# A change to a kernel

A Trainium2 kernel in Tile for eight cores. Each change is traced through the code before it is run; then its result is given, and at the end why.

## The inputs

From the reference program:

~~~python
kernel_name = 'mk_sandwich_d1_jaxref_r8_66b27e'
_drawn_inputs = setup_float32
def setup_float32(seed: int=0):
    np.random.seed(seed)
    _w = jnp.asarray
    def _L0_attn_setup():
        import jax, jax.numpy as jnp
        import numpy as np
        H = 16
        HD = 64
        W = 128
        G = 32
        EPS = 1e-06
        NEG = -1e+30
        key = jax.random.key(0)
        ks = jax.random.split(key, 7)
        B, S, D = (1, 1024, 128)
        inner = H * HD
        s = 0.02
        return {'x': jax.random.normal(ks[0], (B, S, D), jnp.float32), 'norm_w': jnp.ones((D,), jnp.float32), 'w_q': jax.random.normal(ks[1], (D, inner), jnp.float32) * s, 'w_k': jax.random.normal(ks[2], (D, inner), jnp.float32) * s, 'w_v': jax.random.normal(ks[3], (D, inner), jnp.float32) * s, 'w_out': jax.random.normal(ks[4], (inner, D), jnp.float32) * s, 'scorer_w': jax.random.normal(ks[5], (D, 1), jnp.float32) * s, 'scorer_b': jnp.zeros((1,), jnp.float32)}
    _L0_attn_in = _L0_attn_setup()
    def _L0_ffn_setup():
        import jax, jax.numpy as jnp
        import numpy as np
        NUM_EXPERTS = 8
        CAPACITY = 80
        key = jax.random.key(0)
        ks = jax.random.split(key, 5)
        D, E, F = (128, NUM_EXPERTS, 512)
        inputs = jax.random.normal(ks[0], (2, 256, D), dtype=jnp.float32)
        gate_w = jax.random.normal(ks[1], (D, E), dtype=jnp.float32) * 0.02
        gate_b = jnp.zeros((E,), dtype=jnp.float32)
        w1 = jax.random.normal(ks[2], (E, D, F), dtype=jnp.float32) * 0.02
        b1 = jnp.zeros((E, F), dtype=jnp.float32)
        w2 = jax.random.normal(ks[3], (E, F, D), dtype=jnp.float32) * 0.02
        b2 = jnp.zeros((E, D), dtype=jnp.float32)
        return {'inputs': inputs, 'gate_w': gate_w, 'gate_b': gate_b, 'w1': w1, 'b1': b1, 'w2': w2, 'b2': b2}
    _L0_ffn_in = _L0_ffn_setup()
    _d = {'L0_attn_x': _L0_attn_in['x'], 'L0_attn_norm_w': _L0_attn_in['norm_w'], 'L0_attn_w_q': _L0_attn_in['w_q'], 'L0_attn_w_k': _L0_attn_in['w_k'], 'L0_attn_w_v': _L0_attn_in['w_v'], 'L0_attn_w_out': _L0_attn_in['w_out'], 'L0_attn_scorer_w': _L0_attn_in['scorer_w'], 'L0_attn_scorer_b': _L0_attn_in['scorer_b'], 'L0_ffn_gate_w': _L0_ffn_in['gate_w'], 'L0_ffn_gate_b': _L0_ffn_in['gate_b'], 'L0_ffn_w1': _L0_ffn_in['w1'], 'L0_ffn_b1': _L0_ffn_in['b1'], 'L0_ffn_w2': _L0_ffn_in['w2'], 'L0_ffn_b2': _L0_ffn_in['b2']}
    _x0 = _d['L0_attn_x']
    _d['L0_attn_x'] = jax.random.normal(jax.random.fold_in(jax.random.key(0), 1), (1, 2048, 128), dtype=_x0.dtype)
    del _x0
    return _d
def setup_float32(seed=0):
    import zlib
    import numpy as np
    out = dict(_drawn_inputs(seed))
    spreads = {'L0_attn_norm_w': (1.0, 0.2),
     'L0_ffn_gate_b': (0.0, 0.1),
     'L0_ffn_b1': (0.0, 0.1),
     'L0_ffn_b2': (0.0, 0.1)}
    factors = {'L0_attn_w_q': 3.087, 'L0_attn_w_k': 3.775}
    for name, (base, spread) in spreads.items():
        noise = np.random.default_rng([zlib.crc32(name.encode()), seed]).standard_normal(out[name].shape)
        drawn = base * np.exp(spread * noise) if base else spread * noise
        out[name] = jnp.asarray(drawn.astype(out[name].dtype))
    for name, factor in factors.items():
        out[name] = (out[name] * factor).astype(out[name].dtype)
    return out
def setup_inputs():
    return {k: jnp.asarray(v).astype(jnp.bfloat16) for k, v in setup_float32(0).items()}
~~~

## The kernel

This version passes the check below.

~~~python
import concourse.bass as bass
from concourse import mybir
F32 = mybir.dt.float32
F16 = mybir.dt.float16
BF = mybir.dt.bfloat16
I32 = mybir.dt.int32
ALU = mybir.AluOpType
ACTF = mybir.ActivationFunctionType
AX = mybir.AxisListType
GROUPS = [list(range(8))]
NEG = -1.0e30
TINY = 1.1754943508222875e-38
def input_shard_spec():
    return {"L0_attn_x": (None, ("core_a", "core_b", "hbm"), None)}
def kernel(tc, ins, outs):
    nc = tc.nc
    v, s, g, pe, sp = nc.vector, nc.scalar, nc.gpsimd, nc.tensor, nc.sync
    x = ins["L0_attn_x"][0]
    out = outs[0]
    with tc.sbuf_pool(name="sb", bufs=1) as sb, \
         tc.psum_pool(name="pa", bufs=3) as pa, \
         tc.psum_pool(name="pb", bufs=2) as pb, \
         tc.manual_schedule(engines={mybir.EngineType.PE, mybir.EngineType.Activation, mybir.EngineType.DVE}):
        def T(shape, dt, name):
            return sb.tile(shape, dt, name=name)
        def PA(shape, dt=F32):
            return pa.tile(shape, dt, name="A", tag="A")
        def PB(shape, dt=F32):
            return pb.tile(shape, dt, name="B", tag="B")
        def mm(o_, l_, r_, start, stop=True):
            return pe.matmul(o_, lhsT=l_, rhs=r_, start=start, stop=stop, skip_group_check=True)
        xp = T([128, 2, 128], BF, "xp")
        sp.dma_start(out=xp[:], in_=x.rearrange("(p t) d -> p t d", t=2))
        nwc = T([128, 1], BF, "nwc")
        nwr = T([128, 128], BF, "nwr")
        swr = T([128, 128], BF, "swr")
        s.dma_start(out=nwr[:], in_=ins["L0_attn_norm_w"][:].unsqueeze(0).to_broadcast([128, 128]))
        sp.dma_start(out=swr[:], in_=ins["L0_attn_scorer_w"][:, :].rearrange("d o -> o d").to_broadcast([128, 128]))
        s.dma_start(out=nwc[:], in_=ins["L0_attn_norm_w"][:].unsqueeze(1))
        s.preload_act_table_set("natural_log_exp_and_others")
        gw = T([128, 8], BF, "gw")
        sp.dma_start(out=gw[:], in_=ins["L0_ffn_gate_w"][:, :])
        wk = T([128, 1024], BF, "wk")
        wq = T([128, 1024], BF, "wq")
        wv = T([128, 1024], BF, "wv")
        sp.dma_start(out=wk[:], in_=ins["L0_attn_w_k"][:, :])
        s.dma_start(out=wq[:], in_=ins["L0_attn_w_q"][:, :])
        sp.dma_start(out=wv[:], in_=ins["L0_attn_w_v"][:, :])
        gbr = T([128, 8], BF, "gbr")
        wob = T([128, 8, 128], BF, "wob")
        sp.dma_start(out=wob[:], in_=ins["L0_attn_w_out"][:, :].rearrange("(c p) d -> p c d", p=128))
        sp.dma_start(out=gbr[:], in_=ins["L0_ffn_gate_b"][:].unsqueeze(0).to_broadcast([128, 8]))
        b1 = T([128, 512], BF, "b1")
        b2 = T([80, 8, 128], BF, "b2")
        w1 = T([128, 8, 512], BF, "w1")
        w2 = T([128, 8, 4, 128], BF, "w2")
        eps5 = T([128, 1], F32, "eps5")
        g.memset(eps5[:], 1e-5)
        eps11 = T([128, 1], F32, "eps11")
        g.memset(eps11[:], 1e-11)
        warm_r = T([128, 512], F16, "warm_r")
        v.memset(warm_r[:], 0.0)
        one32 = T([128, 128], F32, "one32")
        v.memset(one32[:], 1.0)
        negt = T([128, 256], F32, "negt")
        v.memset(negt[:], -TINY)
        oneh = T([128, 128], F16, "oneh")
        v.memset(oneh[:], 1.0)
        oneb = T([128, 128], BF, "oneb")
        g.memset(oneb[:], 1.0)
        cand = T([16, 2, 66], F32, "cand")
        v.memset(cand[:], 0.0)
        kgbd = T([128, 8, 64], F16, "kgbd")
        v.memset(kgbd[:], 0.0)
        vg = T([128, 4, 65], F16, "vg")
        id32 = T([128, 128], F32, "id32")
        g.affine_select(out=id32[:], in_=one32[:], compare_op=ALU.is_equal, fill=0.0, base=0,
                        pattern=[[1, 128]], channel_multiplier=-1)
        idb = T([128, 128], BF, "idb")
        g.tensor_copy(out=idb[:], in_=id32[:])
        idh = T([128, 128], F16, "idh")
        g.tensor_copy(out=idh[:], in_=id32[:])
        tie = T([128, 2, 256], F32, "tie")
        for t in range(2):
            g.affine_select(out=tie[:, t], in_=negt[:], compare_op=ALU.is_gt, fill=0.0, base=t,
                            pattern=[[-1, 2], [-2, 128]], channel_multiplier=2)
        bias2 = T([128, 1], F32, "bias2")
        g.memset(bias2[:], 2.0)
        def iota32(shape, pattern, base, cm, name, dt=F32):
            t = T(shape, I32, name + "_i")
            g.iota(t[:], pattern=pattern, base=base, channel_multiplier=cm)
            f = T(shape, dt, name)
            g.tensor_copy(out=f[:], in_=t[:])
            return f
        z16 = T([128, 2, 129], F16, "z16")
        li_ = T([128, 2], I32, "li_")
        g.iota(li_[:], pattern=[[1, 2]], base=0, channel_multiplier=2)
        g.tensor_copy(out=z16[:, :, 128], in_=li_[:])
        slot4 = iota32([128, 4, 32], [[0, 4], [1, 32]], 0, 0, "slot4")
        pid_i = T([1, 1], I32, "pid_i")
        wp = PA([128, 512])
        for _ in range(8):
            mm(wp[:], warm_r[:, 0:128], warm_r[:], True)
        def rsqrt(dst, src, scale, bias, name):
            ln = T([128, 2], F32, name)
            s.activation(out=ln[:], in_=src, func=ACTF.Ln, scale=scale, bias=bias)
            s.activation(out=dst, in_=ln[:], func=ACTF.Exp, scale=-0.5)
            return ln
        def stats(src, name):
            st = T([128, 2, 6], F32, name + "_st")
            mv = T([128, 2, 2], F32, name + "_mv")
            for t in range(2):
                v.bn_stats(out=st[:, t], in_=src[:, t])
            for t in range(2):
                v.bn_aggr(out=mv[:, t], in_=st[:, t])
            return mv
        xTp = PA([128, 256], BF)
        for t in range(2):
            pe.transpose(xTp[:, t * 128:(t + 1) * 128], in_=xp[:, t], identity=idb[:])
        mvx = stats(xp, "xp")
        rz = T([128, 2], F32, "rz")
        rsqrt(rz[:], mvx[:, :, 1], 1.0 + 1e-6, eps11[:, 0:1], "lnz")
        rx = T([128, 2], F32, "rx")
        rsqrt(rx[:], mvx[:, :, 1], 1.0, eps5[:, 0:1], "lnrx")
        ws = T([128, 128], F32, "ws")
        v.tensor_tensor(out=ws[:], in0=nwr[:], in1=swr[:], op=ALU.mult)
        nmr = T([128, 2], F32, "nmr")
        jk = [T([128, 256], F32, "jk0"), T([128, 256], F32, "jk1")]
        dot = T([128, 2], F32, "dot")
        for t in range(2):
            v.scalar_tensor_tensor(out=jk[t][:, 0:128], in0=xp[:, t], scalar=mvx[:, t, 0:1], in1=ws[:], op0=ALU.subtract,
                                   op1=ALU.mult, accum_out=dot[:, t:t + 1])
            if t == 0:
                v.scalar_tensor_tensor(out=nmr[:], in0=mvx[:, :, 0], scalar=-1.0, in1=rz[:], op0=ALU.mult, op1=ALU.mult)
        sc = T([128, 2], F32, "sc")
        v.tensor_tensor(out=sc[:], in0=dot[:], in1=rz[:], op=ALU.mult)
        for t in range(2):
            s.activation(out=z16[:, t, 0:128], in_=xp[:, t], func=ACTF.Identity, scale=rz[:, t:t + 1], bias=nmr[:, t:t + 1])
        nw32 = T([128, 1], F32, "nw32")
        v.tensor_copy(out=nw32[:], in_=nwc[:])
        rp1 = PB([128, 256])
        for t in range(2):
            pe.transpose(rp1[:, t * 128:(t + 1) * 128], in_=sc[:, t:t + 1].to_broadcast([128, 128]), identity=id32[:])
        hTp = PB([128, 256], F16)
        for t in range(2):
            pe.transpose(hTp[:, t * 128:(t + 1) * 128], in_=z16[:, t, 0:128], identity=idh[:])
        hT = T([128, 256], F16, "hT")
        gw32 = T([128, 8], F32, "gw32")
        g.tensor_copy(out=gw32[:], in_=gw[:])
        s.activation(out=hT[:].rearrange("d (p t) -> d t p", t=2), in_=hTp[:].rearrange("d (t p) -> d t p", t=2),
                     func=ACTF.Copy, scale=nw32[:, 0:1])
        xT = T([128, 256], BF, "xT")
        s.copy(out=xT[:], in_=xTp[:])
        def ranks(rp, col, name):
            rk = T([128, 2], F32, name)
            for b in range(2):
                rk_i = v.scalar_tensor_tensor(out=jk[b][:].rearrange("p (t q) -> p t q", t=2), in0=rp, scalar=col(b),
                                              in1=tie[:, b].rearrange("p (t q) -> p t q", t=2), op0=ALU.subtract,
                                              op1=ALU.is_gt, accum_out=rk[:, b:b + 1])
            ranks.last = rk_i
            return rk
        pid = g.partition_id()
        g.store(pid_i[0:1, 0:1], pid)
        for _ in range(2):
            mm(wp[:], warm_r[:, 0:128], warm_r[:], True)
        rk1 = ranks(rp1[:].rearrange("p (t q) -> p t q", t=2), lambda b: sc[:, b:b + 1], "rk1")
        oh1 = T([128, 2, 32], F16, "oh1")
        v.tensor_tensor(out=oh1[:], in0=slot4[:, 0].unsqueeze(1).to_broadcast([128, 2, 32]), in1=rk1[:].unsqueeze(2).to_broadcast([128, 2, 32]), op=ALU.is_equal)
        oh1s = T([128, 2, 32], F32, "oh1s")
        v.tensor_tensor(out=oh1s[:], in0=slot4[:, 0].unsqueeze(1).to_broadcast([128, 2, 32]), in1=rk1[:].unsqueeze(2).to_broadcast([128, 2, 32]), op=ALU.is_equal)
        kT = T([128, 8, 256], F16, "kT")
        qT = T([128, 8, 256], F16, "qT")
        va = T([128, 2, 16, 65], F16, "va")
        g.memset(va[:, :, :, 64:65], 1.0)
        zero32 = T([128, 128], F32, "zero32")
        g.memset(zero32[:], 0.0)
        cmask = T([128, 128], BF, "cmask")
        g.affine_select(out=cmask[:], in_=zero32[:], compare_op=ALU.is_ge, fill=NEG,
                        base=0, pattern=[[1, 128]], channel_multiplier=-1)
        cm4 = cmask[:].unsqueeze(1).to_broadcast([128, 4, 128])
        PT = T([128, 2, 2, 2, 512], F16, "PT")
        def project(wt, dst, c4, *evac):
            p = PA([128, 4, 256])
            for c in range(4):
                cc_ = c4 * 4 + c
                mm(p[:, c], wt[:, cc_ * 128:(cc_ + 1) * 128], hT[:], c % 2 == 0)
            n_ = 4 // len(evac)
            es_ = [f(out=dst[:, c4 * 4 + n_ * i:c4 * 4 + n_ * i + n_], in_=p[:, n_ * i:n_ * i + n_]) for i, f in enumerate(evac)]
            if len(es_) == 2:
                tc.declare_no_dep(es_[1].ins, es_[0].ins, reason="separate banks")
        sps = {}
        def score_mm(hf, w):
            p = PA([128, 2, 512])
            sps[hf, w] = p
            for par in range(2):
                mm(p[:, par].rearrange("p (c q) -> p c q", c=4), idb[:], cm4, True, False)
            for c in range(4):
                cc_ = hf * 4 + c
                for par in range(2):
                    sl = slice(64 * par, 64 * par + 64)
                    mm(p[:, par, c * 128:(c + 1) * 128], kT[sl, cc_, w * 128:(w + 1) * 128],
                       qT[sl, cc_, w * 128:(w + 1) * 128], False)
        def score_exp(hf, w):
            s.activation(out=PT[:, w, hf], in_=sps[hf, w][:], func=ACTF.Exp, scale=0.125, bias=bias2[:, 0:1])
        vps = {}
        def value_mm(w):
            p = PA([128, 1024])
            vps[w] = p
            for c in range(2):
                mm(p[:, c * 512:(c + 1) * 512], hT[:, w * 128:(w + 1) * 128], wv[:, c * 512:(c + 1) * 512], True)
        def value_evac(w, c0, c1, evac):
            evac(out=va[:, w, c0:c1, 0:64], in_=vps[w][:].rearrange("p (h d) -> p h d", h=16)[:, c0:c1])
        project(wk, kT, 0, s.copy)
        project(wq, qT, 0, v.tensor_copy, s.copy)
        cpt = PB([128, 512])
        cp = cpt[0:16, 0:260].rearrange("p (b f) -> p b f", b=2)
        n = 0
        for b in range(2):
            for t in range(2):
                mm(cp[:, b, 0:129], oh1[:, t].rearrange("p (s b) -> p b s", b=2)[:, b], z16[:, t], n == 0, t == 1)
                n += 1
        for b in range(2):
            for t in range(2):
                mm(cp[:, b, 129:130], oh1s[:, t].rearrange("p (s b) -> p b s", b=2)[:, b], sc[:, t:t + 1], False, t == 1)
        for t in range(2):
            mm(cpt[:, 320:352], sc[:, t:t + 1].to_broadcast([128, 128]), oh1s[:, t], False, t == 1)
        gpp = PB([128, 3, 8])
        mm(gpp[:, 2], oneb[:], gw[:], True)
        for t in range(2):
            mm(gpp[:, t], xT[:, t * 128:(t + 1) * 128], gw[:], False)
        v.tensor_copy(out=cand[:].bitcast(F16)[:, :, 0:129], in_=cp[:, :, 0:129])
        v.tensor_copy(out=cand[:, :, 65:66], in_=cp[:, :, 129:130])
        candr = T([128, 32], F32, "candr")
        v.tensor_copy(out=candr[:], in_=cpt[:, 320:352])
        evs = T([128, 2, 66], F32, "evs")
        evr = T([128, 8, 32], F32, "evr")
        with tc.collective(replica_groups=GROUPS, shared_outs=[evs[:], evr[:]], sems=1) as cc:
            (recv,) = cc.sems
            inc = cc.remote_dma_broadcast_einops(evs[:].rearrange("p a b -> p (a b)"), cand[:].rearrange("p a b -> p (a b)"),
                                                 remote_sem=recv, repeat="R p f -> S (R p) f")
            inc += cc.remote_dma_broadcast_einops(evr[:], candr[:], remote_sem=recv, repeat="R p f -> S p R f")
            trig = [i for i in nc.cur_bb.bb.instructions if i.engine == mybir.EngineType.Pool][-1]
            cc.wait_inc(recv, inc, acquire=[evs[:], evr[:]])
        sg = T([128, 8], F32, "sg")
        v.tensor_copy(out=sg[:], in_=gpp[:, 2])
        nX8 = T([128, 2, 8], F32, "nX8")
        for t in range(2):
            v.scalar_tensor_tensor(out=nX8[:, t], in0=sg[:], scalar=mvx[:, t, 0:1], in1=gpp[:, t], op0=ALU.mult, op1=ALU.subtract)
        pid_f = T([1, 1], F32, "pid_f")
        v.tensor_copy(out=pid_f[:], in_=pid_i[:])
        project(wk, kT, 1, v.tensor_copy)
        project(wq, qT, 1, s.copy)
        score_mm(0, 0)
        score_exp(0, 0)
        pidp = PB([128, 1])
        mm(pidp[:], one32[0:1, :], pid_f[:], True)
        own = T([128, 1], F32, "own")
        v.tensor_copy(out=own[:], in_=pidp[:])
        with tc.issue_after(trig):
            pc_i = T([128, 1], I32, "pc_i")
            g.iota(pc_i[:], pattern=[[0, 1]], base=0, channel_multiplier=1)
            sb_i = T([128, 1], I32, "sb_i")
            v.tensor_scalar(out=sb_i[:], in0=pc_i[:], scalar1=4, scalar2=8, op0=ALU.arith_shift_right, op1=ALU.arith_shift_left)
            sb_f = T([128, 1], F32, "sb_f")
            v.tensor_copy(out=sb_f[:], in_=sb_i[:])
            rel = T([128, 1], F32, "rel")
            v.scalar_tensor_tensor(out=rel[:], in0=own[:], scalar=-256.0, in1=sb_f[:], op0=ALU.mult, op1=ALU.add)
            posq = iota32([128, 256], [[1, 256]], 0, 0, "posq")
            g.memset(vg[:, :, 64:65], 1.0)
            ev = evs[:].bitcast(F16)
            rows = evr[:].rearrange("p r (q b) -> p b (r q)", b=2)
            rk2 = ranks(rows, lambda b: evs[:, b, 65:66], "rk2")
            rank2_i = ranks.last
            score_mm(0, 1)
            score_exp(0, 1)
            value_mm(0)
            oh2 = T([128, 2, 4, 32], F16, "oh2")
            v.tensor_tensor(out=oh2[:].rearrange("p b j k -> p b (j k)"),
                            in0=slot4[:].rearrange("p j k -> p (j k)").unsqueeze(1).to_broadcast([128, 2, 128]),
                            in1=rk2[:].unsqueeze(2).to_broadcast([128, 2, 128]), op=ALU.is_equal)
            gi = T([128, 2], F16, "gi")
            v.tensor_scalar(out=gi[:], in0=ev[:, :, 128], scalar1=rel[:, 0:1], scalar2=None, op0=ALU.add)
            score_mm(1, 0)
            score_exp(1, 0)
            hgp = PB([128, 33])
            for b in range(2):
                mm(hgp[:, 0:32], ev[:, b, 0:128], oh2[:, b, 0], b == 0, b == 1)
            for b in range(2):
                mm(hgp[:, 32:33], oh2[:, b].rearrange("p j k -> p (j k)"), gi[:, b:b + 1], False, b == 1)
            value_evac(0, 0, 4, v.tensor_copy)
            score_mm(1, 1)
            score_exp(1, 1)
            hg = T([128, 32], F16, "hg")
            v.tensor_scalar(out=hg[:], in0=hgp[:, 0:32], scalar1=nw32[:, 0:1], scalar2=None, op0=ALU.mult)
            gic = T([128, 1], F32, "gic")
            v.tensor_copy(out=gic[:], in_=hgp[:, 32:33])
            gmask = T([128, 256], BF, "gmask")
            v.tensor_scalar(out=gmask[:], in0=posq[:], scalar1=gic[:, 0:1], scalar2=NEG, op0=ALU.is_lt, op1=ALU.mult)
            value_evac(0, 4, 8, v.tensor_copy)
            kgp = PB([128, 8, 32])
            for c in range(8):
                mm(kgp[:, c], wk[:, c * 128:(c + 1) * 128], hg[:], c == 0)
            vgp = PB([128, 4, 64])
            wv4 = wv[:].rearrange("p (a g b d) -> p a b g d", a=2, g=4, b=2)
            for j in range(4):
                mm(vgp[32 * j:32 * j + 32], hg[:], wv4[:, j // 2, j % 2], True)
            v.tensor_copy(out=kgbd[0:64, :, 0:32], in_=kgp[0:64])
            v.tensor_copy(out=kgbd[64:128, :, 32:64], in_=kgp[64:128])
            PG = T([128, 4, 256], F16, "PG")
            gm2 = gmask[:].unsqueeze(1).to_broadcast([128, 2, 256])
            pgp = PA([128, 4, 256])
            for hf in range(2):
                mm(pgp[:, 2 * hf:2 * hf + 2], idb[:], gm2, True, False)
            for gg in range(4):
                for k in range(2):
                    mm(pgp[64 * k:64 * k + 64, gg], kgbd[:, gg + 4 * k], qT[:, gg + 4 * k], False)
            for w in range(2):
                sl = slice(w * 128, w * 128 + 128)
                s.activation(out=PG[:, :, sl], in_=pgp[:, :, sl], func=ACTF.Exp, scale=0.125, bias=bias2[:, 0:1])
            v.tensor_copy(out=vg[:, :, 0:64], in_=vgp[:])
            value_evac(0, 8, 16, v.tensor_copy)
            value_mm(1)
            value_evac(1, 0, 16, s.copy)
            o16 = T([128, 2, 1024], F16, "o16")
            rl = T([128, 2, 4, 4], F32, "rl")
            oT = T([128, 8, 256], F16, "oT")
            pvt = {}
            pva = {}
            def pv_local(hf, w):
                if (hf, w) == (1, 0):
                    pvt[hf, w] = [PB([128, 260]), PB([128, 260])]
                else:
                    p = pva[hf, w] = PA([128, 2, 512])
                    pvt[hf, w] = [p[:, 0], p[:, 1]]
                for k in range(2):
                    for gg in range(4):
                        mm(pvt[hf, w][k][:, gg * 65:gg * 65 + 65], PT[:, w, hf, k, gg * 128:gg * 128 + 128], va[:, w, 8 * hf + 2 * gg + k], gg == 0, False)
            def pv_global(hf, w):
                for gg in range(4):
                    for k in range(2):
                        j = 2 * hf + k
                        sl = slice(32 * j, 32 * j + 32)
                        mm(pvt[hf, w][k][:, gg * 65:gg * 65 + 65], PG[sl, gg, w * 128:(w + 1) * 128], vg[sl, gg], False)
            def parts(hf, w):
                o_ = o16[:, w, hf * 512:(hf + 1) * 512].rearrange("p (g k d) -> p k g d", g=4, k=2)
                r_ = rl[:, w, hf * 2:hf * 2 + 2]
                if (hf, w) == (1, 0):
                    for k in range(2):
                        yield pvt[hf, w][k][:].rearrange("p (g d) -> p g d", g=4), r_[:, k], o_[:, k]
                else:
                    pv = pva[hf, w][:, :, 0:260].rearrange("p k (g d) -> p k g d", g=4)
                    yield pv, r_, o_
            def recip(hf, w):
                for pv, r_, o_ in parts(hf, w):
                    v.reciprocal(out=r_, in_=pv[..., 64])
            def normalise(hf, w):
                for pv, r_, o_ in parts(hf, w):
                    v.tensor_tensor(out=o_, in0=pv[..., 0:64], in1=r_.unsqueeze(len(r_.shape)).to_broadcast(list(o_.shape)), op=ALU.mult)
            def flip(hf, w, evac):
                if len(evac) == 2:
                    tp = PA([128, 2, 1024], F16)[:, :, 0:256].rearrange("p a (c q) -> p a c q", c=2)
                    for c in range(4):
                        cc_ = hf * 4 + c
                        pe.transpose(tp[:, c // 2, c % 2], in_=o16[:, w, cc_ * 128:(cc_ + 1) * 128], identity=idh[:])
                    es_ = [f(out=oT[:, hf * 4 + 2 * i:hf * 4 + 2 * i + 2, w * 128:(w + 1) * 128], in_=tp[:, i]) for i, f in enumerate(evac)]
                    tc.declare_no_dep(es_[1].ins, es_[0].ins, reason="separate banks")
                    return
                tp = (PA if (hf, w) == (0, 0) else PB)([128, 4, 128], F16)
                for c in range(4):
                    cc_ = hf * 4 + c
                    pe.transpose(tp[:, c], in_=o16[:, w, cc_ * 128:(cc_ + 1) * 128], identity=idh[:])
                evac[0](out=oT[:, hf * 4:hf * 4 + 4, w * 128:(w + 1) * 128], in_=tp[:])
            xc = T([128, 2, 128], F32, "xc")
            for t in range(2):
                g.tensor_scalar(out=xc[:, t], in0=xp[:, t], scalar1=mvx[:, t, 0:1], scalar2=None, op0=ALU.subtract)
            lnx = T([128, 2, 128], F32, "lnx")
            for t in range(2):
                g.tensor_scalar(out=lnx[:, t], in0=xc[:, t], scalar1=rx[:, t:t + 1], scalar2=None, op0=ALU.mult)
            vxe = T([128, 2], F32, "vxe")
            v.tensor_scalar(out=vxe[:], in0=mvx[:, :, 1], scalar1=1.0 + 1e-5, scalar2=None, op0=ALU.add)
            pv_local(0, 0)
            pv_local(1, 0)
            pv_global(0, 0)
            pv_global(1, 0)
            recip(0, 0)
            recip(1, 0)
            normalise(0, 0)
            normalise(1, 0)
            oT2 = oT[:].rearrange("p c (q t) -> p c t q", t=2)
            def project_out(hf):
                for t in range(2):
                    for c in range(4 * hf, 4 * hf + 4):
                        mm(a[:, t], oT2[:, c, t], wob[:, c], False, c == 7)
            pv_local(0, 1)
            pv_global(0, 1)
            recip(0, 1)
            normalise(0, 1)
            flip(0, 0, [s.copy])
            pv_local(1, 1)
            pv_global(1, 1)
            recip(1, 1)
            normalise(1, 1)
            flip(1, 0, [s.copy])
            a_ = PA([128, 2, 512])
            a = a_[:, :, 0:128]
            for t in range(2):
                mm(a[:, t], id32[:], lnx[:, t], True, False)
            flip(0, 1, [s.copy])
            flip(1, 1, [s.copy, v.tensor_copy])
            project_out(0)
            project_out(1)
            ew = T([128, 8], F32, "ew")
            for e in range(8):
                g.memset(ew[:, e:e + 1], 2.0 ** -e)
            triI = T([128, 128], F16, "triI")
            g.affine_select(out=triI[:], in_=oneh[:], compare_op=ALU.is_ge, fill=0.0,
                            base=0, pattern=[[1, 128]], channel_multiplier=-1)
            triS = T([128, 128], F16, "triS")
            g.affine_select(out=triS[:], in_=oneh[:], compare_op=ALU.is_gt, fill=0.0,
                            base=0, pattern=[[1, 128]], channel_multiplier=-1)
            eoff = T([128, 2, 8], F16, "eoff")
            eo_i = T([128, 2, 8], I32, "eo_i")
            g.iota(eo_i[:], pattern=[[0, 2], [256, 8]], base=-1, channel_multiplier=0)
            eo_f = T([128, 2, 8], F32, "eo_f")
            g.tensor_copy(out=eo_f[:], in_=eo_i[:])
            g.tensor_scalar(out=eoff[:], in0=eo_f[:], scalar1=1.0 / 128.0, scalar2=None, op0=ALU.mult)
            cslot = iota32([128, 8, 80], [[256, 8], [1, 80]], 0, 0, "cslot", F16)
            prow = iota32([128, 8], [[256, 8]], 0, 1, "prow")
            e256 = iota32([128, 8], [[256, 8]], 0, 0, "e256")
            rid = iota32([128, 8, 8], [[1, 8], [0, 8]], 0, 0, "rid")
            rlow = T([128, 8, 8], F32, "rlow")
            g.tensor_scalar(out=rlow[:], in0=rid[:], scalar1=own[:, 0:1], scalar2=None, op0=ALU.is_lt)
            g.memset(b1[:], 0.0)
            sp.dma_start(out=b2[:], in_=ins["L0_ffn_b2"][:, :].unsqueeze(0).to_broadcast([80, 8, 128]))
            sp.dma_start(out=b1[0:8], in_=ins["L0_ffn_b1"][:, :])
            after = mybir.DependencyInfo(mybir.DependencyClass.Sync, mybir.DependencyReason.DATA)
            for h in range(4):
                ld = sp.dma_start(out=w1[:, 2 * h:2 * h + 2], in_=ins["L0_ffn_w1"][2 * h:2 * h + 2].rearrange("e d f -> d e f"))
                tc.add_manual_dep(ld.ins, rank2_i.ins.name, after, reason="leave the queues to the exchange")
            for h in range(4):
                ld = sp.dma_start(out=w2[:, 2 * h:2 * h + 2], in_=ins["L0_ffn_w2"][2 * h:2 * h + 2].rearrange("e (p c) d -> p e c d", c=4))
                tc.add_manual_dep(ld.ins, rank2_i.ins.name, after, reason="leave the queues to the exchange")
            selx = T([128, 640], F16, "selx")
            sely = T([128, 640], F16, "sely")
            g.memset(selx[:], 1.0)
            g.affine_select(out=sely[:], in_=selx[:], compare_op=ALU.is_ge, fill=0.0, base=0,
                            pattern=[[1, 640]], channel_multiplier=-80)
            g.affine_select(out=selx[:], in_=sely[:], compare_op=ALU.is_ge, fill=0.0, base=79,
                            pattern=[[-1, 640]], channel_multiplier=80)
        as_ = T([128, 2, 128], F32, "as_")
        sta = T([128, 2, 6], F32, "sta")
        mva = T([128, 2, 2], F32, "mva")
        c1_ = s.copy(out=as_[:, 1], in_=a[:, 1])
        b0_ = v.bn_stats(out=sta[:, 0], in_=a[:, 0])
        c0_ = s.copy(out=as_[:, 0], in_=a[:, 0])
        b1_ = v.bn_stats(out=sta[:, 1], in_=a[:, 1])
        tc.declare_no_dep(b0_.ins, c1_.ins, reason="separate banks")
        tc.declare_no_dep(b1_.ins, c0_.ins, reason="separate banks")
        for t in range(2):
            v.bn_aggr(out=mva[:, t], in_=sta[:, t])
        wp = PB([128, 512])
        for k in range(1):
            mm(wp[:], warm_r[:, 0:128], warm_r[:], True)
        aTp = PB([128, 256])
        for t in (1, 0):
            pe.transpose(aTp[:, t * 128:(t + 1) * 128], in_=as_[:, t], identity=id32[:])
        aT = T([128, 256], F32, "aT")
        s.copy(out=aT[:], in_=aTp[:])
        ra = T([128, 2], F32, "ra")
        lna = rsqrt(ra[:], mva[:, :, 1], 1.0, eps5[:, 0:1], "lna")
        ra2 = T([128, 2], F32, "ra2")
        s.activation(out=ra2[:], in_=lna[:], func=ACTF.Exp, scale=-1.0)
        gap = PB([128, 2, 8])
        for t in range(2):
            mm(gap[:, t], aT[:, t * 128:(t + 1) * 128], gw32[:], t == 0)
        c2 = T([128, 2], F32, "c2")
        for t in range(2):
            v.scalar_tensor_tensor(out=jk[t][:, 0:128], in0=a[:, t], scalar=2.0 / 128.0, in1=xc[:, t], op0=ALU.mult, op1=ALU.mult,
                                   accum_out=c2[:, t:t + 1])
        v1 = T([128, 2], F32, "v1")
        v2 = T([128, 2], F32, "v2")
        v.scalar_tensor_tensor(out=v2[:], in0=ra2[:], scalar=-1e-5, in1=vxe[:], op0=ALU.mult, op1=ALU.add)
        v.tensor_tensor(out=v1[:], in0=c2[:], in1=ra[:], op=ALU.mult)
        v.tensor_tensor(out=v1[:], in0=v1[:], in1=v2[:], op=ALU.add)
        r1 = T([128, 2], F32, "r1")
        rsqrt(r1[:], v1[:], 1.0, 0.0, "lnr")
        s.preload_act_table_set("gelu_apprx_tanh_and_others")
        ng = T([128, 2, 8], F32, "ng")
        nL = T([128, 2, 8], F32, "nL")
        for t in range(2):
            v.scalar_tensor_tensor(out=ng[:, t], in0=sg[:], scalar=mva[:, t, 0:1], in1=gap[:, t], op0=ALU.mult, op1=ALU.subtract)
        for t in range(2):
            v.scalar_tensor_tensor(out=nL[:, t], in0=ng[:, t], scalar=ra[:, t:t + 1], in1=nX8[:, t], op0=ALU.mult, op1=ALU.add)
        u = T([128, 2, 128], F32, "u")
        nb = T([128, 2], F32, "nb")
        nbr = T([128, 2], F32, "nbr")
        nlg = T([128, 2, 8], F32, "nlg")
        def u_(t):
            v.scalar_tensor_tensor(out=u[:, t], in0=a[:, t], scalar=ra[:, t:t + 1], in1=xc[:, t], op0=ALU.mult, op1=ALU.add)
        v.scalar_tensor_tensor(out=nb[:], in0=mva[:, :, 0], scalar=-1.0, in1=ra[:], op0=ALU.mult, op1=ALU.mult)
        for t in range(2):
            v.scalar_tensor_tensor(out=nlg[:, t], in0=nL[:, t], scalar=r1[:, t:t + 1], in1=gbr[:], op0=ALU.mult, op1=ALU.subtract)
        v.tensor_tensor(out=nbr[:], in0=nb[:], in1=r1[:], op=ALU.mult)
        u_(0)
        mn = T([128, 2], F32, "mn")
        v.tensor_reduce(out=mn[:], in_=nlg[:], axis=AX.X, op=ALU.min)
        eqw = T([128, 2, 8], F32, "eqw")
        e2 = T([128, 2], F32, "e2")
        for t in range(2):
            v.scalar_tensor_tensor(out=eqw[:, t], in0=nlg[:, t], scalar=mn[:, t:t + 1], in1=ew[:], op0=ALU.is_equal, op1=ALU.mult,
                                   accum_out=e2[:, t:t + 1])
        m1 = T([128, 2, 8], F16, "m1")
        for t in range(2):
            v.tensor_scalar(out=m1[:, t], in0=eqw[:, t], scalar1=2.0, scalar2=e2[:, t:t + 1], op0=ALU.mult, op1=ALU.is_gt)
        u_(1)
        t16 = T([128, 2, 128], F16, "t16")
        for t in range(2):
            s.activation(out=t16[:, t], in_=u[:, t], func=ACTF.Identity, scale=r1[:, t:t + 1], bias=nbr[:, t:t + 1])
        w1v = w1[:].rearrange("p e (f c) -> p e c f", c=4)
        b1v = b1[:].rearrange("p (f c) -> p c f", c=4)
        hh = T([128, 4, 4, 160], F16, "hh")
        yb = T([128, 8, 128], F16, "yb")
        hps = [None] * 4
        def bias1(u_):
            hps[u_] = PA([128, 2, 512])
            for c in range(4):
                mm(hps[u_][:, c // 2, (c % 2) * 160:(c % 2) * 160 + 160], b1v[:, c], selx[:, u_ * 160:(u_ + 1) * 160], c % 2 == 0, False)
        def ffn1(u_):
            for c in range(4):
                for k in range(2):
                    e = 2 * u_ + k
                    o0 = (c % 2) * 160 + k * 80
                    mm(hps[u_][:, c // 2, o0:o0 + 80], w1v[:, e, c], xd[:, e * 80:(e + 1) * 80], False)
            s.activation(out=hh[:, u_].rearrange("p (a b) n -> p a (b n)", a=2), in_=hps[u_][:, :, 0:320], func=ACTF.Gelu_apprx_tanh)
        def ffn2(u_):
            y2 = (PB if u_ == 0 else PA)([128, 2, 128])
            for k in range(2):
                e = 2 * u_ + k
                for c in range(4):
                    mm(y2[0:80, k], hh[:, u_, c, k * 80:(k + 1) * 80], w2[:, e, c], k == 0 and c == 0, c == 3)
            e0 = 2 * u_
            v.tensor_tensor(out=yb[0:80, e0:e0 + 2], in0=y2[0:80], in1=b2[:, e0:e0 + 2], op=ALU.add)
        bias1(0)
        bias1(1)
        for k in range(5):
            mm(wp[:], warm_r[:, 0:128], warm_r[:], True)
        cum = PB([128, 2, 8])
        mm(cum[:], oneh[:], eoff[:], True, False)
        mm(cum[:, 0], triI[:], m1[:, 0], False, False)
        mm(cum[:, 1], triI[:], m1[:, 0], False, False)
        mm(cum[:, 0], triS[:], m1[:, 1], False)
        mm(cum[:, 1], triI[:], m1[:, 1], False)
        cnt = PB([128, 8])
        for t in range(2):
            mm(cnt[:], oneh[:], m1[:, t], t == 0, t == 1)
        slot = T([128, 2], F32, "slot")
        for t in range(2):
            v.scalar_tensor_tensor(out=jk[t][:, 0:8], in0=cum[:, t], scalar=1.0, in1=m1[:, t], op0=ALU.mult, op1=ALU.mult,
                                   accum_out=slot[:, t:t + 1])
        oh = T([128, 2, 640], F16, "oh")
        cs_ = cslot[:].rearrange("p e j -> p (e j)")
        xd = T([128, 640], F16, "xd")
        for hf in range(2):
            for t in range(2):
                sl = slice(hf * 320, hf * 320 + 320)
                v.tensor_scalar(out=oh[:, t, sl], in0=cs_[:, sl], scalar1=slot[:, t:t + 1], scalar2=None, op0=ALU.is_equal)
        cnts = T([128, 8], F32, "cnts")
        v.tensor_copy(out=cnts[:], in_=cnt[:])
        for hf in range(2):
            xdp = PB([128, 320])
            for t in range(2):
                mm(xdp[:], t16[:, t], oh[:, t, hf * 320:(hf + 1) * 320], t == 0, t == 1)
            if hf:
                v.tensor_copy(out=xd[:, 320:640], in_=xdp[:])
            else:
                s.copy(out=xd[:, 0:320], in_=xdp[:])
        call = T([128, 8, 8], F32, "call")
        with tc.collective(replica_groups=GROUPS, shared_outs=[call[:]], sems=1) as cc:
            (recv,) = cc.sems
            inc = cc.remote_dma_broadcast_einops(call[:], cnts[:], remote_sem=recv, repeat="R p f -> S p R f")
            trig2 = [i for i in nc.cur_bb.bb.instructions if i.engine == mybir.EngineType.Pool][-1]
            cc.wait_inc(recv, inc, acquire=[call[:]])
        ffn1(0)
        ffn1(1)
        srp = PB([128, 256])
        for t in range(2):
            pe.transpose(srp[:, t * 128:(t + 1) * 128], in_=slot[:, t:t + 1].to_broadcast([128, 128]), identity=id32[:])
        srow = T([128, 256], F16, "srow")
        v.tensor_copy(out=srow[:], in_=srp[:])
        bias1(2)
        ffn1(2)
        cb = T([128, 8, 256], F16, "cb")
        with tc.issue_after(trig2):
            x1 = T([128, 2, 128], F32, "x1")
            for t in range(2):
                g.tensor_scalar(out=x1[:, t], in0=u[:, t], scalar1=nb[:, t:t + 1], scalar2=mvx[:, t, 0:1], op0=ALU.add, op1=ALU.add)
            for e in range(8):
                eng = g if e in (6, 7) else v
                eng.tensor_scalar(out=cb[0:80, e], in0=srow[0:80], scalar1=prow[0:80, e:e + 1], scalar2=None, op0=ALU.is_equal)
        bias1(3)
        ffn1(3)
        s.preload_act_table_set("natural_log_exp_and_others")
        d = T([128, 2, 8], F32, "d")
        v.tensor_tensor(out=d[:], in0=nlg[:], in1=mn[:].unsqueeze(2).to_broadcast([128, 2, 8]), op=ALU.subtract)
        ex = T([128, 2, 8], F32, "ex")
        s.activation(out=ex[:], in_=d[:], func=ACTF.Exp, scale=-1.0)
        ffn2(0)
        ffn2(1)
        cl = T([128, 8, 8], F32, "cl")
        v.tensor_tensor(out=cl[:], in0=call[:], in1=rlow[:], op=ALU.mult)
        off = T([128, 8], F32, "off")
        v.tensor_reduce(out=off[:], in_=cl[:].rearrange("p r e -> p e r"), axis=AX.X, op=ALU.add)
        ffn2(2)
        yp = PB([128, 2, 128])
        def combine(es_):
            for e in es_:
                for t in range(2):
                    mm(yp[:, t], cb[0:80, e, t * 128:(t + 1) * 128], yb[0:80, e], t == 0 and e == 0, e == 7)
        ffn2(3)
        combine(range(2))
        combine(range(2, 8))
        v.tensor_tensor(out=off[:], in0=off[:], in1=e256[:], op=ALU.subtract)
        gps = T([128, 2], F32, "gps")
        for t in range(2):
            v.scalar_tensor_tensor(out=jk[t][:, 0:8], in0=off[:], scalar=slot[:, t:t + 1], in1=m1[:, t], op0=ALU.add, op1=ALU.mult,
                                   accum_out=gps[:, t:t + 1])
        es = T([128, 2], F32, "es")
        v.tensor_reduce(out=es[:], in_=ex[:], axis=AX.X, op=ALU.add)
        epsg = T([128, 2], F32, "epsg")
        v.scalar_tensor_tensor(out=epsg[:], in0=es[:], scalar=1e-5, in1=es[:], op0=ALU.mult, op1=ALU.mult)
        keep = T([128, 2], F32, "keep")
        v.tensor_scalar(out=keep[:], in0=gps[:], scalar1=79.5, scalar2=None, op0=ALU.is_lt)
        mvy = stats(yp, "y")
        lny = T([128, 2], F32, "lny")
        for t in range(2):
            s.activation(out=lny[:, t:t + 1], in_=mvy[:, t, 1:2], func=ACTF.Ln, scale=1.0, bias=epsg[:, t:t + 1])
        ry = T([128, 2], F32, "ry")
        s.activation(out=ry[:], in_=lny[:], func=ACTF.Exp, scale=-0.5)
        yc = T([128, 2, 128], F32, "yc")
        ob = T([128, 2, 128], BF, "ob")
        for t in range(2):
            v.tensor_scalar(out=yc[:, t], in0=yp[:, t], scalar1=mvy[:, t, 0:1], scalar2=keep[:, t:t + 1],
                            op0=ALU.subtract, op1=ALU.mult)
        for t in range(2):
            v.scalar_tensor_tensor(out=ob[:, t], in0=yc[:, t], scalar=ry[:, t:t + 1], in1=x1[:, t], op0=ALU.mult, op1=ALU.add)
        oall = T([128, 8, 256], BF, "oall")
        with tc.collective(replica_groups=GROUPS, shared_outs=[oall[:]], sems=1) as cc:
            (recv,) = cc.sems
            inc = cc.remote_dma_broadcast_einops(oall[:], ob[:].rearrange("p t d -> p (t d)"), remote_sem=recv, repeat="R p f -> S p R f")
            cc.wait_inc(recv, inc, acquire=[oall[:]])
        sp.dma_start(out=out[0].rearrange("(r p t) d -> p r (t d)", r=8, t=2), in_=oall[:])
~~~

## The check

Each version is built for the chip and then run in the instruction-level simulator with its race detector on. The run must end, and the outputs must be finite and agree with the reference within bounds. A version can fail by a data race, a semaphore race, a deadlock, NaN or inf, wrong values, a read of memory that it has not written, or a refusal by the build. The simulator fills memory that was never written with NaN and refuses most reads of bytes that still belong to an earlier tile. Tile gives a tile its slot at its first write; tiles of one tag take their slots in the order in which the code first writes them, while other ready work may be reordered; a deadlock over slots is found when the kernel is built.

## Change 1, to the kernel above

~~~diff
--- before.py
+++ after.py
@@ -9,6 +9,8 @@
 AX = mybir.AxisListType
 GROUPS = [list(range(8))]
 NEG = -1.0e30
+RL_LO = 1.0 / 6.0e4
+RL_HI = 1.0 / 0.05
 TINY = 1.1754943508222875e-38
 def input_shard_spec():
     return {"L0_attn_x": (None, ("core_a", "core_b", "hbm"), None)}
@@ -406,9 +408,83 @@
             for t in range(2):
                 mm(a[:, t], id32[:], lnx[:, t], True, False)
             flip(0, 1, [s.copy])
+            okc = T([128, 2], F32, "okc")
+            rlf = rl[:].rearrange("p w k g -> p (w k g)")
+            v.scalar_tensor_tensor(out=jk[0][:, 0:32], in0=rlf, scalar=RL_LO, in1=rlf, op0=ALU.max, op1=ALU.is_equal,
+                                   accum_out=okc[:, 0:1])
+            v.scalar_tensor_tensor(out=jk[1][:, 0:32], in0=rlf, scalar=RL_HI, in1=rlf, op0=ALU.min, op1=ALU.is_equal,
+                                   accum_out=okc[:, 1:2])
             flip(1, 1, [s.copy, v.tensor_copy])
+            okp = PB([128, 1])
+            for k in range(2):
+                mm(okp[0:1], okc[:, k:k + 1], one32[:, 0:1], k == 0, k == 1)
+            bad = T([1, 1], I32, "bad")
+            v.tensor_scalar(out=bad[:], in0=okp[0:1], scalar1=-1.0, scalar2=float(2 * 128 * 32), op0=ALU.mult, op1=ALU.add)
             project_out(0)
             project_out(1)
+            engs = (mybir.EngineType.PE, mybir.EngineType.Activation, mybir.EngineType.DVE)
+            unsafe = nc.values_load(bad[0:1, 0:1], engines=engs, min_val=0, max_val=2 * 128 * 32,
+                                    skip_runtime_bounds_check_because="a count of at most 2 * 128 * 32")
+            nmx = T([128, 2], F32, "nmx")
+            sm = T([128, 4], F32, "sm")
+            sms = T([128, 2], F32, "sms")
+            mq = T([128, 160], F32, "mq")
+            sS = T([128, 2, 160], F32, "sS")
+            kcat = T([128, 8, 160], F16, "kcat")
+            p16 = T([128, 2, 128], F16, "p16")
+            g16 = T([128, 128], F16, "g16")
+            pT = T([128, 3, 128], F16, "pT")
+            def shifted(w):
+                ws_ = slice(w * 128, w * 128 + 128)
+                v.memset(g16[:], 0.0)
+                v.tensor_copy(out=kcat[:, :, 0:128], in_=kT[:, :, ws_])
+                for k in range(2):
+                    sl = slice(64 * k, 64 * k + 64)
+                    v.tensor_copy(out=kcat[sl, :, 128:160], in_=kgbd[sl, :, 32 * k:32 * k + 32])
+                mp = PB([128, 160])
+                mm(mp[:, 0:128], cmask[:], idb[:], True)
+                mm(mp[:, 128:160], gmask[:, ws_], idb[:, 0:32], False)
+                s.copy(out=mq[:], in_=mp[:])
+                for c in range(8):
+                    sp_ = PA([128, 2, 512])
+                    for k in range(2):
+                        sl = slice(64 * k, 64 * k + 64)
+                        mm(sp_[:, k, 0:160], qT[sl, c, ws_], kcat[sl, c], True)
+                    v.tensor_tensor(out=sS[:], in0=sp_[:, :, 0:160], in1=mq[:].unsqueeze(1).to_broadcast([128, 2, 160]), op=ALU.add)
+                    v.tensor_reduce(out=nmx[:], in_=sS[:], axis=AX.X, op=ALU.max)
+                    v.tensor_scalar(out=nmx[:], in0=nmx[:], scalar1=-0.125, scalar2=None, op0=ALU.mult)
+                    for k in range(2):
+                        s.activation(out=p16[:, k], in_=sS[:, k, 0:128], func=ACTF.Exp, scale=0.125, bias=nmx[:, k:k + 1],
+                                     accum_out=sm[:, k:k + 1])
+                        g0 = 64 * (c // 4) + 32 * k
+                        s.activation(out=g16[:, g0:g0 + 32], in_=sS[:, k, 128:160], func=ACTF.Exp, scale=0.125, bias=nmx[:, k:k + 1],
+                                     accum_out=sm[:, 2 + k:3 + k])
+                    v.tensor_tensor(out=sms[:], in0=sm[:, 0:2], in1=sm[:, 2:4], op=ALU.add)
+                    v.reciprocal(out=sms[:], in_=sms[:])
+                    tp = PB([128, 3, 128], F16)
+                    for k in range(2):
+                        pe.transpose(tp[:, k], in_=p16[:, k], identity=idh[:])
+                    pe.transpose(tp[:, 2], in_=g16[:], identity=idh[:])
+                    s.copy(out=pT[:], in_=tp[:])
+                    for k in range(2):
+                        j = 2 * (c // 4) + k
+                        js = slice(32 * j, 32 * j + 32)
+                        op_ = PB([128, 64])
+                        mm(op_[:], pT[:, k], va[:, w, 2 * c + k, 0:64], True, False)
+                        mm(op_[:], pT[js, 2], vg[js, c % 4, 0:64], False)
+                        v.tensor_scalar(out=o16[:, w, c * 128 + k * 64:c * 128 + k * 64 + 64], in0=op_[:],
+                                        scalar1=sms[:, k:k + 1], scalar2=None, op0=ALU.mult)
+            with tc.If(unsafe != 0, preferred_fallthrough_block=False):
+                shifted(0)
+            with tc.If(unsafe != 0, preferred_fallthrough_block=False):
+                shifted(1)
+                for w in range(2):
+                    for hf in range(2):
+                        flip(hf, w, [s.copy])
+                for t in range(2):
+                    mm(a[:, t], id32[:], lnx[:, t], True, False)
+                project_out(0)
+                project_out(1)
             ew = T([128, 8], F32, "ew")
             for e in range(8):
                 g.memset(ew[:, e:e + 1], 2.0 ** -e)
~~~

### Trace

1. The diff, by hunk.
 - Constants `RL_LO` = 1/60000 and `RL_HI` = 20.
 - After `flip(0, 1, ...)`: `okc` [128,2] F32 and two DVE reductions of `rl` through `jk[0]` and `jk[1]`.
 - After `flip(1, 1, ...)`: `okp` (tag B, one bank), two fp32 matmuls, and `bad` [1,1] I32.
 - After `project_out`: a register load on PE, Activation and DVE; nine new SBUF tiles; `shifted(w)`, using tags A and B.
 - Two `tc.If` blocks. The second also rewrites `oT` and `a`.

2. Is `rl` fully written before `rlf` reads it? `rl` is [128,2,4,4], and `r_ = rl[:, w, hf * 2:hf * 2 + 2]`. The calls `recip(0,0)`, `recip(1,0)`, `recip(0,1)` and `recip(1,1)` fill w=0 and w=1 with rows 0:2 and 2:4. All four precede `okc` on the manually ordered DVE queue. 2*4*4 = 32 columns matches `jk[0][:, 0:32]`, and `jk` tiles are 256 wide.

3. The count. `max(rl, RL_LO) == rl` gives 1 per element at or above the bound, and `min(rl, RL_HI) == rl` gives 1 at or below it. Max and min return one operand unchanged, so equality is exact. Each `okc` entry is at most 32. The two matmuls sum 128 rows twice: 2*128*32 = 8192 when all are safe. `bad` = -8192 + 8192 = 0, exact in fp32 and in the int32 output. The constant `float(2 * 128 * 32)` agrees.

4. Legality of these operands. `okp[0:1]` is [1,1]; lhsT `okc[:, k:k+1]` has K=128 and M=1; rhs `one32[:, 0:1]` has N=1, both fp32 in SBUF. `k == 0` starts the group and `k == 1` adds to it. DVE reads only partition 0 of `okp`, the partition written. `bad` lies in SBUF, so its int32 output meets no PSUM rule.

5. Which way does the branch go on these inputs? q has spread about sqrt(128)*0.02*3.087 = 0.70, and k about 0.85. A 64-term dot then has spread about 8*0.60 = 4.8, times 0.125 about 0.6, with `norm_w` widening it somewhat. The first row of a window may have a single term, exp(2 + s). Falling below 0.05 needs s under -5, about eight spreads. The largest sum has 128 + 32 terms near 7.4 times 1.2, about 1400, far below 60000. `bad` should be 0, and the fallback should be skipped on all cores. No collective sits inside the branches, so cores need not agree.

6. Tag B slots. Up to `okp`, B holds the pair of `pvt[1, 0]`, then `flip(1, 0)` and `flip(0, 1)`. The pair is free after `normalise(1, 0)`, and each flip after its `s.copy`. `okp` takes the slot of `flip(1, 0)`; `flip(1, 1)` has two evacuators and uses tag A. Does PE wait in a circle? `flip(1, 1)` on PE needs `normalise(1, 1)`, which lies before the `okc` work on DVE. `okp` needs `okc`, which needs only `rl`. The DVE copy of `flip(1, 1)` follows `okc` and needs PE transposes that precede `okp`. No cycle remains.

7. Tags inside the branch. A has three two-bank slots, and `a_` holds one. `sp_` for c=0, 1, ..., 7 rotates through the other two, each freed by the add into `sS`. B: `mp` is freed by `s.copy(out=mq[:])`; for each c, `tp` is freed by `s.copy(out=pT[:])`, and each `op_` by its tensor_scalar. At c=0, `op_` k=1 can take the slot of `tp`, whose reader precedes it. `flip(0, 0)` uses A and the other flips use B, each with one evacuator. Peak PSUM remains 3*2 + 2 = 8 banks.

8. Are the skipped operands legal, since they are still built? `sp_[:, k, 0:160]` puts row tiles k=0 and k=1 in different banks. This meets the Trainium skill's PSUM page, under which different row tiles may not access one bank at the same time. In `op_`, a K=128 matmul and then a K=32 matmul at partition 32j accumulate in one bank. That shares no moment between distinct row tiles if the first occupies all rows, because the full-height matmul overlaps every row group. `sS` takes one PSUM input and one SBUF input. Exp outputs go to SBUF. Matmul pairs are F16 with F16, BF with BF, F32 with F32, or, in `project_out`, F16 with BF.

9. The branch's values, middle trip c=4, k=1: `g0` = 64+32 = 96, j = 3, `js` = 96:128. The global weights, `vg[js, 0]` and `kcat[64:128, 4, 128:160]` agree. `va` head 9 and o16 column 576 agree. Last trip c=7, k=1: head 15, column 960. `cmask` times identity transposes the mask into [q, key], and the first 32 rows of `gmask` give the global mask. `g16` is cleared and all four `sm` columns are written before use. `a` restarts with `lnx` in both banks before `project_out`.

10. Can work after the branches outrun them? `c1_`, `b0_`, `c0_` and `b1_` read `a`, written by PE before or inside the second block. Their two `declare_no_dep` pairs only remove edges between ScalarE and VectorE reads of separate banks, not edges to PE. Pool and SP have no instruction inside a block, and every register user is in `engs`.

11. Does splitting the code break references held by name? `trig2` is searched in the current block right after its own Pool trigger, so it finds one. `trig` and `rank2_i` lie before the blocks, and later loads carry edges to `rank2_i`. An edge to an earlier block points the right way in time. How the builder draws it, or treats `If` under the manual schedule, is not in the printed lines.

12. Space: `kcat` 2560, `sS` 1280, `pT` 768, `mq` 640, `p16` 512, `g16` 256 and small tiles come to about 6 KiB per partition. The large tiles already there sum to roughly 100 KiB, against about 208 KiB usable.

13. No fault is followed to a failure. The riskiest new access is the conditional rewrite of `a` ahead of `c1_` and `b0_`. PE's tracked writes order it, and `bad` = 0 skips it. The residual risk is build handling of edges across the blocks. The forecast is a pass.

Verdict before the run: it passes the check (chance of passing: 70 in 100).

### Result

The version deadlocked.

~~~text
concourse.bass_interp.DeadlockException: Deadlock detected!
Tile A_593 (needed by I-584, BassTileConditionalBlock from kernel.py::477) is waiting for a slot of tag 'A' (without tag= or offset=, a tile's tag is its name) of pool 'pa' (bufs=3); only 1 of that tag's slots is held (by A_530), but this control-flow block can't start until as many are free as its body uses.
If the tiles on a line above must be live at the same time, raise bufs= for their tag or give some of them another tag.
Core 0, ins I-793, BassTileConditionalBlock from kernel.py::479 deadlocked waiting for instruction I-683, InstMatmult from kernel.py::467 to complete in instruction I-793
Core 0, ins I-793, BassTileConditionalBlock from kernel.py::479 deadlocked waiting for instruction I-746, InstTensorTensor from kernel.py::453 to complete in instruction I-793
Core 0, ins I-793, BassTileConditionalBlock from kernel.py::479 deadlocked waiting for instruction I-595, InstMatmult from kernel.py::33 to complete in instruction I-793
Core 0, ins I-793, BassTileConditionalBlock from kernel.py::479 deadlocked waiting for instruction I-658, InstMatmult from kernel.py::467 to complete in instruction I-793
Core 0, ins I-793, BassTileConditionalBlock from kernel.py::479 deadlocked waiting for instruction I-721, InstTensorTensor from kernel.py::453 to complete in instruction I-793
Core 0, ins I-793, BassTileConditionalBlock from kernel.py::479 deadlocked waiting for instruction I-784, InstTensorCopy from kernel.py::468 to complete in instruction I-793
Core 0, ins I-793, BassTileConditionalBlock 
~~~

## Why change 1 failed

Another version passed the same check. Against the failing version:

~~~diff
--- before.py
+++ after.py
@@ -425,6 +425,9 @@
             engs = (mybir.EngineType.PE, mybir.EngineType.Activation, mybir.EngineType.DVE)
             unsafe = nc.values_load(bad[0:1, 0:1], engines=engs, min_val=0, max_val=2 * 128 * 32,
                                     skip_runtime_bounds_check_because="a count of at most 2 * 128 * 32")
+            fba = PA([128, 2, 512])
+            fbb = PB([128, 256])
+            fbt = PB([128, 4, 128], F16)
             nmx = T([128, 2], F32, "nmx")
             sm = T([128, 4], F32, "sm")
             sms = T([128, 2], F32, "sms")
@@ -441,16 +444,14 @@
                 for k in range(2):
                     sl = slice(64 * k, 64 * k + 64)
                     v.tensor_copy(out=kcat[sl, :, 128:160], in_=kgbd[sl, :, 32 * k:32 * k + 32])
-                mp = PB([128, 160])
-                mm(mp[:, 0:128], cmask[:], idb[:], True)
-                mm(mp[:, 128:160], gmask[:, ws_], idb[:, 0:32], False)
-                s.copy(out=mq[:], in_=mp[:])
+                mm(fbb[:, 0:128], cmask[:], idb[:], True)
+                mm(fbb[:, 128:160], gmask[:, ws_], idb[:, 0:32], False)
+                s.copy(out=mq[:], in_=fbb[:, 0:160])
                 for c in range(8):
-                    sp_ = PA([128, 2, 512])
                     for k in range(2):
                         sl = slice(64 * k, 64 * k + 64)
-                        mm(sp_[:, k, 0:160], qT[sl, c, ws_], kcat[sl, c], True)
-                    v.tensor_tensor(out=sS[:], in0=sp_[:, :, 0:160], in1=mq[:].unsqueeze(1).to_broadcast([128, 2, 160]), op=ALU.add)
+                        mm(fba[:, k, 0:160], qT[sl, c, ws_], kcat[sl, c], True)
+                    v.tensor_tensor(out=sS[:], in0=fba[:, :, 0:160], in1=mq[:].unsqueeze(1).to_broadcast([128, 2, 160]), op=ALU.add)
                     v.tensor_reduce(out=nmx[:], in_=sS[:], axis=AX.X, op=ALU.max)
                     v.tensor_scalar(out=nmx[:], in0=nmx[:], scalar1=-0.125, scalar2=None, op0=ALU.mult)
                     for k in range(2):
@@ -461,18 +462,16 @@
                                      accum_out=sm[:, 2 + k:3 + k])
                     v.tensor_tensor(out=sms[:], in0=sm[:, 0:2], in1=sm[:, 2:4], op=ALU.add)
                     v.reciprocal(out=sms[:], in_=sms[:])
-                    tp = PB([128, 3, 128], F16)
                     for k in range(2):
-                        pe.transpose(tp[:, k], in_=p16[:, k], identity=idh[:])
-                    pe.transpose(tp[:, 2], in_=g16[:], identity=idh[:])
-                    s.copy(out=pT[:], in_=tp[:])
+                        pe.transpose(fbt[:, k], in_=p16[:, k], identity=idh[:])
+                    pe.transpose(fbt[:, 2], in_=g16[:], identity=idh[:])
+                    s.copy(out=pT[:], in_=fbt[:, 0:3])
                     for k in range(2):
                         j = 2 * (c // 4) + k
                         js = slice(32 * j, 32 * j + 32)
-                        op_ = PB([128, 64])
-                        mm(op_[:], pT[:, k], va[:, w, 2 * c + k, 0:64], True, False)
-                        mm(op_[:], pT[js, 2], vg[js, c % 4, 0:64], False)
-                        v.tensor_scalar(out=o16[:, w, c * 128 + k * 64:c * 128 + k * 64 + 64], in0=op_[:],
+                        mm(fbb[:, 0:64], pT[:, k], va[:, w, 2 * c + k, 0:64], True, False)
+                        mm(fbb[:, 0:64], pT[js, 2], vg[js, c % 4, 0:64], False)
+                        v.tensor_scalar(out=o16[:, w, c * 128 + k * 64:c * 128 + k * 64 + 64], in0=fbb[:, 0:64],
                                         scalar1=sms[:, k:k + 1], scalar2=None, op0=ALU.mult)
             with tc.If(unsafe != 0, preferred_fallthrough_block=False):
                 shifted(0)
@@ -480,7 +479,10 @@
                 shifted(1)
                 for w in range(2):
                     for hf in range(2):
-                        flip(hf, w, [s.copy])
+                        for c in range(4):
+                            cc_ = hf * 4 + c
+                            pe.transpose(fbt[:, c], in_=o16[:, w, cc_ * 128:(cc_ + 1) * 128], identity=idh[:])
+                        s.copy(out=oT[:, hf * 4:hf * 4 + 4, w * 128:(w + 1) * 128], in_=fbt[:])
                 for t in range(2):
                     mm(a[:, t], id32[:], lnx[:, t], True, False)
                 project_out(0)
~~~

The rule comes from the message: a control-flow block "can't start until as many are free as its body uses". The blocked one is I-584, from line 477. Counted from the hunk header `+408`, that is the first `with tc.If`, and line 479, where I-793 comes from, is the second. Its body runs `for c in range(8)` with `sp_ = PA([128, 2, 512])`, eight tiles of tag 'A' in a pool with `bufs=3`.

One slot is held by A_530. That is `a_`, the only tile of tag 'A' written before the blocks that is still read after them. It was written by `mm(a[:, t], id32[:], lnx[:, t], True, False)` and is still read after the blocks by `c1_` and `b0_`, so it cannot be released first. Two slots stay free, and the body's demand is larger. The message does not say whether that demand is counted as eight or capped at three. I-793, the second block, then waits on instructions of the first that never run.

The repair cures it. Hunk 1 declares `fba`, `fbb` and `fbt` before the blocks. Hunk 2 removes `mp` and `sp_`, hunk 3 `tp` and `op_`, and hunk 4 the `flip` calls, one of which took tag 'A' for (0, 0). The bodies then need one A tile and two B tiles, which fit beside `a_`. The tag B demand of the failing bodies is not named in the message.

On a chip. The build stops while the instructions are being ordered, so no program exists and nothing reaches a chip.

The trace in hindsight. Step 7 went wrong. It treated the branch body as straight code: "A has three two-bank slots, and `a_` holds one. `sp_` for c=0, 1, ..., 7 rotates through the other two". It assumed that the block could start with two free slots because each `sp_` is read before a later one needs its slot. The block is scheduled as one unit, so its demand must be met before it starts.

The printed code had the numbers: eight `PA` calls in `shifted(0)`, nine in the second block with `flip(0, 0)`, three slots, and `a_` live across both. Counting the bodies' tiles against the free slots would have raised the question.

Step 7's "Peak PSUM remains 3*2 + 2 = 8 banks" is a right capacity figure, but it does not answer that question. Step 13 placed the residual risk in edges across the blocks, not in slots, and its forecast of a pass was false. Step 5's reading that the fallback is skipped could not help, because the ordering stops at build.

To carry over. When a conditional block is added whose body creates pool tiles, and a tile of the same tag that the body does not use stays live past it, count the tiles its body makes of that tag against the slots free at its start, subtracting every such tile; reuse inside the body does not reduce that demand to one tile at a time.
